# A change to a kernel

A Trainium2 kernel in raw Bass. Each change is traced through the code before it is run; then its result is given, and at the end why.

## The inputs

From the reference program:

~~~python
kernel_name = 'mk_dlrm_tower_d1_rec_r8_e66ad3'
~~~

The reference program's inputs, by name, type and shape:

~~~text
r_dense_features: float32 [2048, 128]
ids: int32 [2048, 26]
tbl_0: float32 [12500, 128]
tbl_1: float32 [1250, 128]
tbl_2: float32 [1250, 128]
tbl_3: float32 [1250, 128]
tbl_4: float32 [1000, 128]
tbl_5: float32 [1000, 128]
tbl_6: float32 [1250, 128]
tbl_7: float32 [12500, 128]
tbl_8: float32 [12500, 128]
tbl_9: float32 [125000, 128]
tbl_10: float32 [12500, 128]
tbl_11: float32 [1000, 128]
tbl_12: float32 [1250, 128]
tbl_13: float32 [1000, 128]
tbl_14: float32 [12500, 128]
tbl_15: float32 [12500, 128]
tbl_16: float32 [1000, 128]
tbl_17: float32 [1250, 128]
tbl_18: float32 [1000, 128]
tbl_19: float32 [12500, 128]
tbl_20: float32 [1000, 128]
tbl_21: float32 [1250, 128]
tbl_22: float32 [1000, 128]
tbl_23: float32 [1000, 128]
tbl_24: float32 [12500, 128]
tbl_25: float32 [1250, 128]
W_top1: float32 [607, 512]
b_top1: float32 [512]
W_top2: float32 [512, 256]
b_top2: float32 [256]
W_top3: float32 [256, 1]
~~~

## The kernel

This version passes the check below.

~~~python
from contextlib import ExitStack
import concourse.bass as bass
from concourse import mybir
F32 = mybir.dt.float32
I32 = mybir.dt.int32
U32 = mybir.dt.uint32
F32R = mybir.dt.float32r
ALU = mybir.AluOpType
ACT = mybir.ActivationFunctionType
B, D, F = 2048, 128, 26
C = F + 1
T = 128
PAIR = 2 * T
NP = B // PAIR
N1, N2 = 512, 256
QUAD = 4
GS = T // 4
COLS = 2
EACH = 4 // COLS
WIDE = 128 // COLS
BLK = EACH * C
BLKC = EACH * F
GB = 8
NG = GS // GB
NH = NG // 2
RISE = WIDE * (COLS - 1) + BLK
HALF = C // 2
RPC = 9
KP = RPC * HALF
NCH = C * HALF // KP
M1, M2 = N1 // 128, N2 // 128
SEL = 9
VS = 1000
VC = -(-VS // 128)
VP = VS // VC
SPRAY = VP // 16 * 16
STAGES = 2 * BLKC * GS // (VC * D)
RING = 3
EARLY = 2
FIRST = 3
PARTS = (0, 2, 5, SEL)
NGATHER = F - SEL
QUADS = [range(k, min(k + QUAD, NGATHER)) for k in range(0, NGATHER, QUAD)]
NQ = len(QUADS)
HIGH = -(1 << 12)
def feature_order(sizes):
    last = [n for n in range(F) if sizes[n] == VS][-SEL:]
    return [n for n in range(F) if n not in last] + last
def pair_rows():
    rows = [C * p + k for p in range(C - 1) for k in range(HALF)]
    return rows + list(range(HALF, 2 * HALF))
def selections(q, first, second):
    if first:
        starts = [0] + [FIRST + p * (SEL - FIRST) // (NQ - 1) for p in range(NQ)]
        return range(starts[q], starts[q + 1])
    n, early = NQ, EARLY if second else 1
    if not second:
        q, n = q - 1, n - 1
        if q < 0:
            return range(0)
    return range(early + q * (SEL - early) // n, early + (q + 1) * (SEL - early) // n)
def program(nc, x_t, ids, ids_t, tables, w_dense, w_pairs, b1, w2, b2, w3, out):
    ctx = ExitStack()
    with ctx:
        def sb(name, shape, dt=F32):
            return ctx.enter_context(nc.sbuf_tensor(name, shape, dt))
        def ps(name):
            return ctx.enter_context(nc.psum_tensor(name, [128, 512], F32))
        def sem(name):
            return ctx.enter_context(nc.semaphore(name))
        square = nc.dram_tensor("square", (C * F, PAIR), F32, kind="Internal").ap()
        ident = sb("ident", [128, 128])
        index = sb("index", [T, 2 * NP * F], I32)
        rows = [sb(f"rows{a}", [T, NGATHER, D]) for a in range(2)]
        feats = [sb(f"feats{a}", [D, GS, 4, C]) for a in range(2)]
        both_prods = sb("prods", [128, 2 * BLKC * GS])
        prods = [both_prods[:, a * BLKC * GS:(a + 1) * BLKC * GS].rearrange("p (c g) -> p c g", c=BLKC)
                 for a in range(2)]
        piece = [both_prods[:, k * VC * D:(k + 1) * VC * D].rearrange("p (c d) -> p c d", c=VC)
                 for k in range(STAGES)]
        pairs = sb("pairs", [KP, NCH, PAIR])
        ids_all = [sb(f"ids_all{b}", [128, SEL, PAIR], I32) for b in range(2)]
        row_of = sb("row_of", [128, VC], I32)
        onehot = [sb(f"onehot{k}", [128, VC, PAIR], F32R) for k in range(RING)]
        high = [sb(f"high{k}", [128, VC, D], F32R) for k in range(SEL)]
        low = [sb(f"low{k}", [128, VC, D], F32R) for k in range(SEL)]
        dense = sb("dense", [D, B])
        h1 = sb("h1", [128, M1, PAIR])
        h2 = sb("h2", [128, M2, PAIR])
        wdense = sb("wdense", [D, N1])
        wagain = h1.rearrange("p m s -> p (m s)")[:, 0:N1]
        wpairs = sb("wpairs", [KP, NCH, N1])
        w2s = sb("w2s", [128, M1, N2])
        w3s = sb("w3s", [128, M2])
        b1s = sb("b1s", [128, M1])
        b2s = sb("b2s", [128, M2])
        y = sb("y", [T, B // T])
        p_turn = [ps(f"p_turn{k}") for k in range(2)]
        p_pair = ctx.enter_context(nc.psum_tensor("p_gram", [128, 2, 512], F32))
        p_gram = [p_pair[:, k, :] for k in range(2)]
        masked = p_pair.rearrange("p b (c d) -> p (b c) d", d=D)
        p_sel = [ps(f"p_sel{k}") for k in range(2)]
        p_mlp = ps("p_mlp")
        p_rows = ps("p_rows")
        def bank1(m, tail):
            return (p_turn + p_sel)[m] if tail else p_mlp
        def bank2(m, tail):
            return p_gram[m] if tail else p_mlp
        s_zero = sem("s_zero")
        s_ident = sem("s_ident")
        s_row_of = sem("s_row_of")
        s_rows_kept = sem("s_rows_kept")
        s_dense = sem("s_dense")
        s_weights = sem("s_weights")
        s_wdense = sem("s_wdense")
        s_table = [sem(f"s_table{k}") for k in range(SEL)]
        s_masked = sem("s_masked")
        s_high = sem("s_high")
        s_low = sem("s_low")
        s_index = sem("s_index")
        s_rows = [[sem(f"s_rows{a}_{q}") for q in range(NQ)] for a in range(2)]
        s_turned = sem("s_turned")
        s_feats = sem("s_feats")
        s_fdense = sem("s_fdense")
        s_ids_all = [sem(f"s_ids_all{b}") for b in range(2)]
        s_first_ids = [sem(f"s_first_ids{n}") for n in range(len(PARTS) - 2)] + [s_ids_all[0]]
        s_onehot = sem("s_onehot")
        s_sel = sem("s_sel")
        s_fsel = sem("s_fsel")
        s_gram = sem("s_gram")
        s_prods = sem("s_prods")
        s_stored = [sem(f"s_stored{a}") for a in range(2)]
        s_pairs = sem("s_pairs")
        s_last = [sem(f"s_last{c}") for c in range(NCH)]
        s_h1 = sem("s_h1")
        s_h1r = sem("s_h1r")
        s_h2 = sem("s_h2")
        s_h2r = sem("s_h2r")
        s_y = sem("s_y")
        s_yr = sem("s_yr")
        s_out = sem("s_out")
        s_passed = sem("s_passed")
        def store_quarter(queue, a, js):
            for j in js:
                dst = square.rearrange("(f g) s -> f g s", g=F)
                lo = a * T + j * GS
                at, part = WIDE * (j // EACH) + C * (j % EACH), F * (j % EACH)
                queue.dma_start(dst[:, :, lo:lo + GS], prods[a][at:at + C, part:part + F, :]).then_inc(s_stored[a], 16)
        def load_chunks(queue, tiles, chunks):
            at, n = tiles[0] * T, len(tiles) * T
            for c in chunks:
                done = s_last[min(c, NCH - 1)] if tiles == (1,) else s_pairs
                k = min(RPC, C - 1 - c * RPC)
                if c < NCH:
                    src = bass.AP(square.tensor, C * RPC * c * PAIR + at,
                                  [[C * PAIR, k], [PAIR, HALF], [1, n]])
                    queue.dma_start(pairs[0:k * HALF, c, at:at + n], src).then_inc(done, 16)
                else:
                    src = bass.AP(square.tensor, HALF * PAIR + at, [[PAIR, HALF], [1, n]])
                    queue.dma_start(pairs[KP - HALF:KP, NCH - 1, at:at + n], src).then_inc(done, 16)
        block = ctx.enter_context(nc.Block())
        @block.sync
        def _(sp):
            def load_ids_all(i, b):
                src = ids_t[bass.ds(i, 1), :].to_broadcast([128, SEL * PAIR])
                sp.dma_start(ids_all[b].rearrange("p k s -> p (k s)"), src).then_inc(s_ids_all[b], 16)
            def load_first_ids(n):
                ks = slice(PARTS[n], PARTS[n + 1])
                src = ids_t[0:1, ks.start * PAIR:ks.stop * PAIR].to_broadcast([128, (ks.stop - ks.start) * PAIR])
                sp.dma_start(ids_all[0][:, ks, :].rearrange("p k s -> p (k s)"), src)\
                  .then_inc(s_first_ids[n], 16)
            def load_weights():
                sp.dma_start(wdense[:, :], w_dense[0, :, :]).then_inc(s_weights, 16)
                sp.dma_start(wagain, w_dense[1, :, :]).then_inc(s_weights, 16)
                sp.dma_start(wpairs[:, :, :], w_pairs.rearrange("c p n -> p c n")).then_inc(s_weights, 16)
                sp.dma_start(w2s[:, :, :], w2.rearrange("(k p) n -> p k n", p=128)).then_inc(s_weights, 16)
                sp.dma_start(w3s[:, :], w3).then_inc(s_weights, 16)
                sp.dma_start(b1s[:, :], b1).then_inc(s_weights, 16)
                sp.dma_start(b2s[:, :], b2).then_inc(s_weights, 16)
            sp.dma_start(index[:, :], ids).then_inc(s_index, 16)
            load_first_ids(0)
            for k in range(SEL):
                t = tables[F - 1 - k].rearrange("(p c) d -> p c d", c=VC)
                raw = piece[k % STAGES]
                if k >= STAGES:
                    sp.wait_ge(s_low, k - STAGES + 1)
                for p in (slice(0, SPRAY), slice(SPRAY, VP)):
                    sp.dma_start(raw[p, :, :], t[p, :, :]).then_inc(s_table[k], 16)
                if k < 2:
                    load_first_ids(k + 1)
                if k == 4:
                    load_ids_all(1, 1)
                if k == 1:
                    sp.dma_start(dense[:, 0:PAIR], x_t[:, 0:PAIR]).then_inc(s_dense, 16)
            def store(i, a, first=False, js=range(4)):
                sp.wait_ge(s_prods, (2 * i + a + 1) * NG)
                sp.sem_inc(s_passed, 1)
                if a == 0 and not first:
                    sp.wait_ge(s_pairs, 64 * i)
                store_quarter(sp, a, js)
            def read_back(i, tiles, first=False, chunks=range(NCH + 1)):
                for a in tiles:
                    sp.wait_ge(s_stored[a], 64 * i + 64)
                    sp.sem_inc(s_passed, 1)
                if not first:
                    sp.wait_ge(s_h1, M1 * i)
                load_chunks(sp, tiles, chunks)
            def pair(i, b, first=False, second=False, last=False, late=False):
                if not first:
                    store(i - 1, 1, first=second)
                    read_back(i - 1, (0, 1), first=second)
                if first:
                    sp.dma_start(dense[:, PAIR:B], x_t[:, PAIR:B]).then_inc(s_dense, 16)
                store(i, 0, first=first)
                if not (last or late):
                    sp.wait_ge(s_onehot, SEL * (i + 1))
                    sp.sem_inc(s_passed, 1)
                    load_ids_all(i + 2, b)
                if first:
                    load_weights()
                if last:
                    read_back(i, (0,))
            pair(0, 0, first=True)
            pair(1, 1, second=True)
            with sp.Fori(1, NP // 2 - 1) as h:
                for b in range(2):
                    pair(2 * h + b, b)
            pair(NP - 2, 0, late=True)
            pair(NP - 1, 1, last=True)
            store(NP - 1, 1, js=(0, 1))
            read_back(NP - 1, (1,), chunks=(0, 1))
            sp.wait_ge(s_yr, NP + 1)
            sp.dma_start(out, y[:, :]).then_inc(s_out, 16)
            sp.wait_ge(s_out, 16)
        @block.gpsimd
        def _(pool):
            def pair(i, first=False):
                for a in range(2):
                    for q, quad in enumerate(QUADS):
                        if not first:
                            pool.wait_ge(s_turned, NQ * (2 * i - 2 + a) + q + 1)
                            pool.sem_inc(s_passed, 1)
                        for f in quad:
                            pool.indirect_dma_start(
                                out=rows[a][:, f, :], out_offset=None, in_=tables[f],
                                in_offset=bass.IndirectOffsetOnAxis(
                                    ap=index[:, (2 * i + a) * F + f:(2 * i + a) * F + f + 1].bitcast(U32), axis=0),
                            ).then_inc(s_rows[a][q], 16)
            pool.iota(row_of[:, :], pattern=[[1, VC]], base=0, channel_multiplier=VC).then_inc(s_row_of, 1)
            pool.wait_ge(s_zero, 1)
            pool.affine_select(out=ident[:, :], in_=ident[:, :], compare_op=ALU.not_equal, fill=1.0,
                               base=0, pattern=[[-1, 128]], channel_multiplier=1).then_inc(s_ident, 1)
            pool.wait_ge(s_index, 16)
            pair(0, first=True)
            for i in range(1, NP):
                pair(i)
        @block.tensor
        def _(pe):
            def turn(i, a, q, first=False):
                n = NQ * (2 * i + a) + q
                quad = QUADS[q]
                pe.wait_ge(s_rows[a][q], 16 * len(quad) * (i + 1))
                if not (first and a == 0 and q < 2):
                    pe.wait_ge(s_feats, n - 1)
                for k, f in enumerate(quad):
                    mm = pe.transpose(p_turn[(NQ * a + q) % 2][:, k * T:k * T + T], rows[a][:, f, :],
                                      ident[:, :])
                mm.then_inc(s_turned, 1)
            def select(i, k, first=False, second=False):
                n = SEL * i + k
                pe.wait_ge(s_onehot, n + 1)
                if first or second:
                    pe.wait_ge(s_high, k + 1)
                    pe.wait_ge(s_low, k + 1)
                if not (first and k < 2):
                    pe.wait_ge(s_fsel, n - 1 if SEL % 2 == 0 or k > 0 else n)
                for c in range(VC):
                    hot = onehot[k % RING][0:VP, c, :]
                    for part in (high, low):
                        mm = pe.matmul(p_sel[k % 2][:, 0:PAIR], part[k][0:VP, c, :], hot,
                                       start=(c == 0 and part is high),
                                       stop=(c == VC - 1 and part is low))
                mm.then_inc(s_sel, 1)
            def gram(i, a, banks):
                t = 2 * i + a
                if 0 in banks:
                    pe.wait_ge(s_feats, NQ * (t + 1))
                    pe.wait_ge(s_fsel, SEL * (i + 1))
                    pe.wait_ge(s_fdense, t + 1)
                for b in banks:
                    n = NG * t + b
                    if not (isinstance(n, int) and n < 2):
                        pe.wait_ge(s_prods, n - 1)
                    for k in range(GB):
                        for tile in range(COLS):
                            js = slice(EACH * tile, EACH * tile + EACH)
                            group = feats[a][:, GB * b + k, js, :].rearrange("d j f -> d (j f)")
                            mm = pe.matmul(p_gram[b % 2][WIDE * tile:WIDE * tile + BLK, BLKC * k:BLKC * k + BLKC], group,
                                           feats[a][:, GB * b + k, js, 1:C], start=True, stop=True)
                    mm.then_inc(s_gram, 1)
            def layer1(i, m, first=False):
                if m >= 1:
                    pe.wait_ge(s_h1r, M1 * i + m)
                elif not first:
                    pe.wait_ge(s_yr, i)
                cols = slice(128 * m, 128 * m + 128)
                pe.matmul(bank1(m, False)[:, 0:PAIR], wdense[:, cols], dense[:, bass.ds(i * PAIR, PAIR)],
                          start=True, stop=False)
                if m == 0:
                    pe.wait_ge(s_pairs, 64 * (i + 1))
                for c in range(NCH):
                    mm = pe.matmul(bank1(m, False)[:, 0:PAIR], wpairs[:, c, cols], pairs[:, c, :],
                                   start=False, stop=(c == NCH - 1))
                mm.then_inc(s_h1, 1)
            def layer1_dense(tile):
                for m in range(M1):
                    pe.matmul(bank1(m, True)[:, 0:T], wdense[:, 128 * m:128 * m + 128],
                              dense[:, tile * T:tile * T + T], start=True, stop=False)
            def layer1_pairs(own, last=False):
                for c in range(NCH):
                    if last:
                        pe.wait_ge(s_last[c], 32 if c == NCH - 1 else 16)
                    elif c == 0:
                        pe.wait_ge(s_pairs, 64 * NP)
                    for m in range(M1):
                        mm = pe.matmul(bank1(m, True)[:, 0:T], wpairs[:, c, 128 * m:128 * m + 128],
                                       pairs[:, c, own], start=False, stop=(c == NCH - 1))
                        if c == NCH - 1:
                            mm.then_inc(s_h1, 1)
            def layer2(u, own, blocks=range(M2), tail=False):
                if not tail:
                    pe.wait_ge(s_h1r, M1 * (u + 1))
                for m in blocks:
                    if not tail and m >= 1:
                        pe.wait_ge(s_h2r, M2 * u + m)
                    for k in range(M1):
                        if tail and m == 0:
                            pe.wait_ge(s_h1r, M1 * u + k + 1)
                        mm = pe.matmul(bank2(m, tail)[:, 0:own.stop - own.start],
                                       w2s[:, k, 128 * m:128 * m + 128], h1[:, k, own],
                                       start=(k == 0), stop=(k == M1 - 1))
                    mm.then_inc(s_h2, 1)
            def layer3(u, own):
                for a in range(own.start // T, own.stop // T):
                    for k in range(M2):
                        if a == own.start // T and (k == 0 or own.stop - own.start == T):
                            pe.wait_ge(s_h2r, M2 * u + (k + 1 if own.stop - own.start == T else M2))
                        mm = pe.matmul(p_mlp[:, a:a + 1], h2[:, k, a * T:a * T + T], w3s[:, k:k + 1],
                                       start=(k == 0), stop=(k == M2 - 1))
                mm.then_inc(s_y, 1)
            both = slice(0, PAIR)
            def pair(i, first=False, second=False, last=False):
                if second:
                    gram(0, 1, range(NG))
                for q in range(NQ):
                    if first:
                        for k in selections(q, first, second):
                            select(i, k, first, second)
                    turn(i, 0, q, first)
                    if q < 2 and not (first or second):
                        gram(i - 1, 1, range(NH * q, NH * q + (NH + 1) // 2))
                        if q == 0:
                            select(i, 0)
                        gram(i - 1, 1, range(NH * q + (NH + 1) // 2, NH * q + NH))
                    for k in selections(q, first, second) if not first else ():
                        select(i, k, first, second)
                if second:
                    pe.wait_ge(s_weights, 112)
                    pe.wait_ge(s_wdense, 1)
                    pe.wait_ge(s_dense, 32)
                for q in range(NQ):
                    turn(i, 1, q, first)
                    if q < 2:
                        for m in range(2 * q, 2 * q + 2):
                            if not first:
                                layer1(i - 1, m, first=second)
                            gram(i, 0, range(NH * m // 2, NH * (m + 1) // 2))
                    if first and q < EARLY:
                        select(1, q, second=True)
                    if q in (2, 3) and not first:
                        layer2(i - 1, both, (q - 2,))
                    if q == NQ - 1 and not (first or last):
                        layer3(i - 1, both)
            pe.wait_ge(s_ident, 1)
            pair(0, first=True)
            pair(1, second=True)
            with pe.Fori(2, NP - 1) as i:
                pair(i)
            pair(NP - 1, last=True)
            gram(NP - 1, 1, range(NG))
            layer1_dense(2 * (NP - 1))
            layer3(NP - 2, both)
            layer1_pairs(slice(0, T))
            pe.wait_ge(s_prods, 2 * NP * NG)
            layer2(NP - 1, slice(0, T), tail=True)
            layer1_dense(2 * NP - 1)
            pe.wait_ge(s_yr, NP - 1)
            layer3(NP - 1, slice(0, T))
            layer1_pairs(slice(T, PAIR), last=True)
            layer2(NP, slice(T, PAIR), tail=True)
            pe.wait_ge(s_yr, NP)
            layer3(NP, slice(T, PAIR))
        @block.scalar
        def _(act):
            def keep(i, a, q, first=False):
                quad = QUADS[q]
                act.wait_ge(s_turned, NQ * (2 * i + a) + q + 1)
                dst = feats[a][:, :, :, 1 + quad[0]:1 + quad[-1] + 1].rearrange("d g j f -> d f j g")
                src = p_turn[(NQ * a + q) % 2][:, 0:len(quad) * T].rearrange("d (f j g) -> d f j g", j=4, g=GS)
                nc.scalar.activation(dst, src, ACT.Copy).then_inc(s_feats, 1)
            def high_bits(k):
                act.wait_ge(s_masked, k + 1)
                nc.scalar.activation(high[k][0:VP, :, :], masked[0:VP, :, :], ACT.Copy).then_inc(s_high, 1)
            def keep_dense(i, a):
                src = dense[:, bass.ds((2 * i + a) * T, T)].rearrange("d (j g) -> d j g", j=4)
                nc.scalar.activation(feats[a][:, :, :, 0].rearrange("d g j -> d j g"), src,
                                     ACT.Copy).then_inc(s_fdense, 1)
            def keep_selected(i, k, first=False):
                f = C - 1 - k
                if k == 0 and not first:
                    act.wait_ge(s_gram, NG * 2 * i)
                act.wait_ge(s_sel, SEL * i + k + 1)
                for a in range(2):
                    src = p_sel[k % 2][:, a * T:a * T + T].rearrange("d (j g) -> d j g", j=4)
                    ins = nc.scalar.activation(feats[a][:, :, :, f].rearrange("d g j -> d j g"), src, ACT.Copy)
                ins.then_inc(s_fsel, 1)
            def keep_prods(i, a, banks, first=False):
                t = 2 * i + a
                if first:
                    act.wait_ge(s_low, SEL)
                if banks[0] == 0 and not first:
                    act.wait_ge(s_stored[a], 64 * i)
                for b in banks:
                    act.wait_ge(s_gram, NG * t + b + 1)
                    src = p_gram[b % 2][0:RISE, 0:GB * BLKC].rearrange("p (g c) -> p c g", g=GB)
                    nc.scalar.activation(prods[a][0:RISE, :, GB * b:GB * b + GB], src, ACT.Copy)\
                      .then_inc(s_prods, 1)
            def pair(i, first=False, second=False):
                if not first:
                    act.wait_ge(s_gram, NG * (2 * i - 1))
                keep_dense(i, 0)
                if second:
                    keep_prods(0, 1, range(NG), first=True)
                for q in range(NQ):
                    if first:
                        for k in selections(q, first, second):
                            if k + 2 < SEL:
                                high_bits(k + 2)
                            keep_selected(i, k, first)
                    keep(i, 0, q, first)
                    if not (first or second) and q < 2:
                        keep_prods(i - 1, 1, range(NH * q, NH * q + NH))
                    if second and q == 0:
                        for k in range(EARLY):
                            keep_selected(i, k)
                    if q == 1 and not (first or second):
                        keep_selected(i, 0)
                    for k in selections(q, first, second) if not first else ():
                        keep_selected(i, k, first)
                keep_dense(i, 1)
                for q in range(NQ):
                    keep(i, 1, q, first)
                    if q < 2:
                        keep_prods(i, 0, range(NH * q, NH * q + NH), first=first)
            for k in range(2):
                high_bits(k)
            act.wait_ge(s_dense, 16)
            pair(0, first=True)
            act.wait_ge(s_dense, 32)
            pair(1, second=True)
            with act.Fori(2, NP) as i:
                pair(i)
            keep_prods(NP - 1, 1, range(NG))
            act.wait_ge(s_prods, 2 * NP * NG)
            store_quarter(act, 1, (2, 3))
            act.wait_ge(s_stored[1], 64 * NP)
            load_chunks(act, (1,), (2, 3))
        @block.vector
        def _(dve):
            def split_high(k):
                dve.wait_ge(s_table[k], 32)
                if k > 0:
                    dve.wait_ge(s_low, k)
                raw = piece[k % STAGES]
                nc.vector.tensor_scalar(masked[0:VP, :, :].bitcast(I32), raw[0:VP, :, :].bitcast(I32),
                                        HIGH, None, ALU.bitwise_and).then_inc(s_masked, 1)
            def split_low(k):
                dve.wait_ge(s_masked, k + 1)
                dve.wait_ge(s_high, k + 1)
                raw = piece[k % STAGES]
                nc.vector.tensor_tensor(low[k][0:VP, :, :], raw[0:VP, :, :], masked[0:VP, :, :],
                                        ALU.subtract).then_inc(s_low, 1)
            def make_onehot(i, b, k, first=False):
                if first and k in PARTS:
                    dve.wait_ge(s_first_ids[PARTS.index(k)], 16)
                elif k == 0:
                    dve.wait_ge(s_ids_all[b], 16 * (i // 2 + 1) if isinstance(i, int) else 8 * (i - b) + 16)
                if k >= RING:
                    dve.wait_ge(s_sel, SEL * i + k - RING + 1)
                elif k == 0 and not first:
                    dve.wait_ge(s_sel, SEL * i)
                at = ids_all[b][:, k, :]
                at = bass.AP(at.tensor, at.offset, [list(at.ap[0]), [0, VC], [1, PAIR]])
                of = p_rows[:, 0:VC].bitcast(I32)
                of = bass.AP(of.tensor, of.offset, [list(of.ap[0]), [1, VC], [0, PAIR]])
                nc.vector.tensor_tensor(onehot[k % RING][:, :, :], at, of, ALU.is_equal).then_inc(s_onehot, 1)
            def relu1(u, own, m, tail=False):
                dve.wait_ge(s_h1, M1 * u + m + 1)
                nc.vector.tensor_scalar(h1[:, m, own], bank1(m, tail)[:, 0:own.stop - own.start],
                                        b1s[:, m:m + 1], 0.0, ALU.add, ALU.max).then_inc(s_h1r, 1)
            def relu2(u, own, m, tail=False):
                dve.wait_ge(s_h2, M2 * u + m + 1)
                nc.vector.tensor_scalar(h2[:, m, own], bank2(m, tail)[:, 0:own.stop - own.start],
                                        b2s[:, m:m + 1], 0.0, ALU.add, ALU.max).then_inc(s_h2r, 1)
            def result(u, tile, own):
                own = slice(own.start // T, own.stop // T)
                dve.wait_ge(s_y, u + 1)
                nc.vector.tensor_copy(y[:, bass.ds(tile, own.stop - own.start)], p_mlp[:, own])\
                         .then_inc(s_yr, 1)
            nc.vector.memset(ident[:, :], 0.0).then_inc(s_zero, 1)
            dve.wait_ge(s_row_of, 1)
            nc.vector.tensor_copy(p_rows[:, 0:VC].bitcast(I32), row_of[:, :]).then_inc(s_rows_kept, 1)
            dve.wait_ge(s_rows_kept, 1)
            make_onehot(0, 0, 0, first=True)
            for k in range(SEL):
                split_high(k)
                if k + 1 < SEL:
                    make_onehot(0, 0, k + 1, first=True)
                split_low(k)
            def pair(i, b, second=False, last=False):
                own = slice(0, PAIR)
                for k in range(RING, SEL):
                    make_onehot(i, b, k)
                if second:
                    dve.wait_ge(s_weights, 112)
                    nc.vector.tensor_tensor(wdense[:, :], wdense[:, :], wagain, ALU.add)\
                             .then_inc(s_wdense, 1)
                for m in range(M1):
                    relu1(i - 1, own, m)
                    if m % 2 == 1 and not last:
                        make_onehot(i + 1, 1 - b, m // 2)
                for m in range(M2):
                    relu2(i - 1, own, m)
                result(i - 1, 2 * (i - 1), own)
                if not last:
                    for k in range(M1 // 2, RING):
                        make_onehot(i + 1, 1 - b, k)
            for k in range(RING):
                make_onehot(1, 1, k)
            pair(1, 1, second=True)
            with dve.Fori(1, NP // 2 - 1) as h:
                for b in range(2):
                    pair(2 * h + b, b)
            pair(NP - 2, 0)
            pair(NP - 1, 1, last=True)
            for a in range(2):
                own = slice(a * T, a * T + T)
                for m in range(M1):
                    relu1(NP - 1 + a, own, m, tail=True)
                for m in range(M2):
                    relu2(NP - 1 + a, own, m, tail=True)
                result(NP - 1 + a, 2 * (NP - 1) + a, own)
def kernel(**inputs):
    import numpy as np
    import concourse.bacc as bacc
    from concourse.bass_utils import run_bass_kernel_spmd
    w1 = np.asarray(inputs["W_top1"])
    order = feature_order([inputs[f"tbl_{n}"].shape[0] for n in range(F)])
    place = [0] + [1 + n for n in order]
    f, g = np.triu_indices(C, k=1)
    row_of = {(int(p), int(q)): D + n for n, (p, q) in enumerate(zip(f, g))}
    rows = [row_of[tuple(sorted((place[r // F], place[r % F + 1])))] for r in pair_rows()]
    ids = np.asarray(inputs["ids"])[:, order]
    arrays = {
        "in_x_t": np.ascontiguousarray(np.asarray(inputs["r_dense_features"]).T),
        "in_ids": np.ascontiguousarray(ids.reshape(2 * NP, T, F).transpose(1, 0, 2).reshape(T, 2 * NP * F)),
        "in_ids_t": np.ascontiguousarray(ids.T[:F - 1 - SEL:-1].reshape(SEL, NP, PAIR).transpose(1, 0, 2)
                                         .reshape(NP, SEL * PAIR)),
        "in_w_dense": np.ascontiguousarray(np.stack([w1[0:D], w1[D + len(f):]])),
        "in_w_pairs": np.ascontiguousarray(w1[rows].reshape(NCH, KP, N1)),
        "in_b1": np.ascontiguousarray(np.asarray(inputs["b_top1"]).reshape(M1, 128).T),
        "in_w2": np.ascontiguousarray(inputs["W_top2"]),
        "in_b2": np.ascontiguousarray(np.asarray(inputs["b_top2"]).reshape(M2, 128).T),
        "in_w3": np.ascontiguousarray(np.asarray(inputs["W_top3"]).reshape(M2, 128).T),
    }
    for n in range(F):
        arrays[f"in_table_{n}"] = np.ascontiguousarray(inputs[f"tbl_{order[n]}"])
    nc = bacc.Bacc("TRN2", target_bir_lowering=False, num_devices=1)
    ap = {k: nc.dram_tensor(k, a.shape, mybir.dt.from_np(a.dtype), kind="ExternalInput").ap()
          for k, a in arrays.items()}
    out = nc.dram_tensor("out_y", (T, B // T), F32, kind="ExternalOutput").ap()
    program(nc, ap["in_x_t"], ap["in_ids"], ap["in_ids_t"], [ap[f"in_table_{n}"] for n in range(F)],
            ap["in_w_dense"], ap["in_w_pairs"], ap["in_b1"], ap["in_w2"], ap["in_b2"], ap["in_w3"],
            out)
    r = run_bass_kernel_spmd(nc, [arrays], core_ids=[0])
    return np.ascontiguousarray(r.results[0]["out_y"].T).reshape(B, 1)
~~~

## The check

Each version is built for the chip and then run in the instruction-level simulator with its race detector on. The run must end, and the outputs must be finite and agree with the reference within bounds. A version can fail by a data race, a semaphore race, a deadlock, NaN or inf, wrong values, a read of memory that it has not written, or a refusal by the build. The simulator fills memory that was never written with NaN and refuses most reads of bytes that still belong to an earlier tile.

## Change 1, to the kernel above

~~~diff
--- before.py
+++ after.py
@@ -34,7 +34,8 @@
 VC = -(-VS // 128)
 VP = VS // VC
 SPRAY = VP // 16 * 16
-STAGES = 2 * BLKC * GS // (VC * D)
+RAW = 6
+ORDER = list(range(RAW, SEL)) + list(range(RAW))
 RING = 3
 EARLY = 2
 FIRST = 3
@@ -76,9 +77,13 @@
         both_prods = sb("prods", [128, 2 * BLKC * GS])
         prods = [both_prods[:, a * BLKC * GS:(a + 1) * BLKC * GS].rearrange("p (c g) -> p c g", c=BLKC)
                  for a in range(2)]
-        piece = [both_prods[:, k * VC * D:(k + 1) * VC * D].rearrange("p (c d) -> p c d", c=VC)
-                 for k in range(STAGES)]
-        pairs = sb("pairs", [KP, NCH, PAIR])
+        pairs_h2 = sb("pairs_h2", [128, (NCH + M2) * PAIR])
+        pairs = pairs_h2[0:KP, 0:NCH * PAIR].rearrange("p (c s) -> p c s", c=NCH)
+        h2 = pairs_h2[:, NCH * PAIR:].rearrange("p (m s) -> p m s", m=M2)
+        weights = sb("weights", [128, (NCH + 1) * N1 + M1 * N2])
+        wpairs = weights[0:KP, 0:NCH * N1].rearrange("p (c n) -> p c n", c=NCH)
+        wdense = weights[:, NCH * N1:(NCH + 1) * N1]
+        w2s = weights[:, (NCH + 1) * N1:].rearrange("p (k n) -> p k n", k=M1)
         ids_all = [sb(f"ids_all{b}", [128, SEL, PAIR], I32) for b in range(2)]
         row_of = sb("row_of", [128, VC], I32)
         onehot = [sb(f"onehot{k}", [128, VC, PAIR], F32R) for k in range(RING)]
@@ -86,19 +91,20 @@
         low = [sb(f"low{k}", [128, VC, D], F32R) for k in range(SEL)]
         dense = sb("dense", [D, B])
         h1 = sb("h1", [128, M1, PAIR])
-        h2 = sb("h2", [128, M2, PAIR])
-        wdense = sb("wdense", [D, N1])
-        wagain = h1.rearrange("p m s -> p (m s)")[:, 0:N1]
-        wpairs = sb("wpairs", [KP, NCH, N1])
-        w2s = sb("w2s", [128, M1, N2])
+        masked = h1.rearrange("p m s -> p (m s)").rearrange("p (c d) -> p c d", c=VC)
+        wagain = pairs_h2[:, NCH * PAIR:]
         w3s = sb("w3s", [128, M2])
         b1s = sb("b1s", [128, M1])
         b2s = sb("b2s", [128, M2])
         y = sb("y", [T, B // T])
+        spare = sb("spare", [128, VC * D])
+        homes = [both_prods[:, k * VC * D:(k + 1) * VC * D] for k in range(3)]
+        homes += [pairs_h2[:, 0:VC * D], weights[:, 0:VC * D], weights[:, VC * D:2 * VC * D],
+                  weights[:, 2 * VC * D:], dense[:, B - VC * D:], spare[:, :]]
+        piece = [homes[ORDER.index(k)].rearrange("p (c d) -> p c d", c=VC) for k in range(SEL)]
         p_turn = [ps(f"p_turn{k}") for k in range(2)]
         p_pair = ctx.enter_context(nc.psum_tensor("p_gram", [128, 2, 512], F32))
         p_gram = [p_pair[:, k, :] for k in range(2)]
-        masked = p_pair.rearrange("p b (c d) -> p (b c) d", d=D)
         p_sel = [ps(f"p_sel{k}") for k in range(2)]
         p_mlp = ps("p_mlp")
         p_rows = ps("p_rows")
@@ -110,8 +116,10 @@
         s_ident = sem("s_ident")
         s_row_of = sem("s_row_of")
         s_rows_kept = sem("s_rows_kept")
+        s_first_dense = sem("s_first_dense")
         s_dense = sem("s_dense")
         s_weights = sem("s_weights")
+        s_late = sem("s_late")
         s_wdense = sem("s_wdense")
         s_table = [sem(f"s_table{k}") for k in range(SEL)]
         s_masked = sem("s_masked")
@@ -170,28 +178,32 @@
                 sp.dma_start(ids_all[0][:, ks, :].rearrange("p k s -> p (k s)"), src)\
                   .then_inc(s_first_ids[n], 16)
             def load_weights():
+                sp.wait_ge(s_low, ORDER.index(2) + 1)
+                sp.sem_inc(s_passed, 1)
                 sp.dma_start(wdense[:, :], w_dense[0, :, :]).then_inc(s_weights, 16)
                 sp.dma_start(wagain, w_dense[1, :, :]).then_inc(s_weights, 16)
                 sp.dma_start(wpairs[:, :, :], w_pairs.rearrange("c p n -> p c n")).then_inc(s_weights, 16)
-                sp.dma_start(w2s[:, :, :], w2.rearrange("(k p) n -> p k n", p=128)).then_inc(s_weights, 16)
                 sp.dma_start(w3s[:, :], w3).then_inc(s_weights, 16)
                 sp.dma_start(b1s[:, :], b1).then_inc(s_weights, 16)
                 sp.dma_start(b2s[:, :], b2).then_inc(s_weights, 16)
+            def load_late():
+                sp.wait_ge(s_low, SEL)
+                sp.sem_inc(s_passed, 1)
+                sp.dma_start(w2s[:, :, :], w2.rearrange("(k p) n -> p k n", p=128)).then_inc(s_late, 16)
+                sp.dma_start(dense[:, B - VC * D:], x_t[:, B - VC * D:]).then_inc(s_late, 16)
             sp.dma_start(index[:, :], ids).then_inc(s_index, 16)
             load_first_ids(0)
             for k in range(SEL):
                 t = tables[F - 1 - k].rearrange("(p c) d -> p c d", c=VC)
-                raw = piece[k % STAGES]
-                if k >= STAGES:
-                    sp.wait_ge(s_low, k - STAGES + 1)
+                raw = piece[k]
                 for p in (slice(0, SPRAY), slice(SPRAY, VP)):
                     sp.dma_start(raw[p, :, :], t[p, :, :]).then_inc(s_table[k], 16)
                 if k < 2:
                     load_first_ids(k + 1)
-                if k == 4:
-                    load_ids_all(1, 1)
                 if k == 1:
-                    sp.dma_start(dense[:, 0:PAIR], x_t[:, 0:PAIR]).then_inc(s_dense, 16)
+                    sp.dma_start(dense[:, 0:PAIR], x_t[:, 0:PAIR]).then_inc(s_first_dense, 16)
+            load_ids_all(1, 1)
+            sp.dma_start(dense[:, PAIR:B - VC * D], x_t[:, PAIR:B - VC * D]).then_inc(s_dense, 16)
             def store(i, a, first=False, js=range(4)):
                 sp.wait_ge(s_prods, (2 * i + a + 1) * NG)
                 sp.sem_inc(s_passed, 1)
@@ -209,8 +221,8 @@
                 if not first:
                     store(i - 1, 1, first=second)
                     read_back(i - 1, (0, 1), first=second)
-                if first:
-                    sp.dma_start(dense[:, PAIR:B], x_t[:, PAIR:B]).then_inc(s_dense, 16)
+                if second:
+                    load_late()
                 store(i, 0, first=first)
                 if not (last or late):
                     sp.wait_ge(s_onehot, SEL * (i + 1))
@@ -266,12 +278,25 @@
                     mm = pe.transpose(p_turn[(NQ * a + q) % 2][:, k * T:k * T + T], rows[a][:, f, :],
                                       ident[:, :])
                 mm.then_inc(s_turned, 1)
+            def select_raw(k):
+                pe.wait_ge(s_table[k], 32)
+                pe.wait_ge(s_onehot, k + 1)
+                if k >= 2:
+                    pe.wait_ge(s_fsel, k - 1)
+                for c in range(VC):
+                    mm = pe.matmul(p_sel[k % 2][:, 0:PAIR], piece[k][0:VP, c, :],
+                                   onehot[k % RING][0:VP, c, :].bitcast(F32),
+                                   start=(c == 0), stop=(c == VC - 1))
+                mm.then_inc(s_sel, 1)
             def select(i, k, first=False, second=False):
                 n = SEL * i + k
+                if first and k < RAW:
+                    select_raw(k)
+                    return
                 pe.wait_ge(s_onehot, n + 1)
                 if first or second:
-                    pe.wait_ge(s_high, k + 1)
-                    pe.wait_ge(s_low, k + 1)
+                    pe.wait_ge(s_high, ORDER.index(k) + 1)
+                    pe.wait_ge(s_low, ORDER.index(k) + 1)
                 if not (first and k < 2):
                     pe.wait_ge(s_fsel, n - 1 if SEL % 2 == 0 or k > 0 else n)
                 for c in range(VC):
@@ -365,9 +390,9 @@
                     for k in selections(q, first, second) if not first else ():
                         select(i, k, first, second)
                 if second:
-                    pe.wait_ge(s_weights, 112)
+                    pe.wait_ge(s_weights, 96)
                     pe.wait_ge(s_wdense, 1)
-                    pe.wait_ge(s_dense, 32)
+                    pe.wait_ge(s_dense, 16)
                 for q in range(NQ):
                     turn(i, 1, q, first)
                     if q < 2:
@@ -377,6 +402,8 @@
                             gram(i, 0, range(NH * m // 2, NH * (m + 1) // 2))
                     if first and q < EARLY:
                         select(1, q, second=True)
+                    if q == 2 and second:
+                        pe.wait_ge(s_late, 32)
                     if q in (2, 3) and not first:
                         layer2(i - 1, both, (q - 2,))
                     if q == NQ - 1 and not (first or last):
@@ -409,7 +436,7 @@
                 src = p_turn[(NQ * a + q) % 2][:, 0:len(quad) * T].rearrange("d (f j g) -> d f j g", j=4, g=GS)
                 nc.scalar.activation(dst, src, ACT.Copy).then_inc(s_feats, 1)
             def high_bits(k):
-                act.wait_ge(s_masked, k + 1)
+                act.wait_ge(s_masked, ORDER.index(k) + 1)
                 nc.scalar.activation(high[k][0:VP, :, :], masked[0:VP, :, :], ACT.Copy).then_inc(s_high, 1)
             def keep_dense(i, a):
                 src = dense[:, bass.ds((2 * i + a) * T, T)].rearrange("d (j g) -> d j g", j=4)
@@ -427,7 +454,7 @@
             def keep_prods(i, a, banks, first=False):
                 t = 2 * i + a
                 if first:
-                    act.wait_ge(s_low, SEL)
+                    act.wait_ge(s_low, 3)
                 if banks[0] == 0 and not first:
                     act.wait_ge(s_stored[a], 64 * i)
                 for b in banks:
@@ -441,10 +468,11 @@
                 keep_dense(i, 0)
                 if second:
                     keep_prods(0, 1, range(NG), first=True)
+                    high_bits(4)
                 for q in range(NQ):
                     if first:
                         for k in selections(q, first, second):
-                            if k + 2 < SEL:
+                            if RAW <= k + 2 < SEL:
                                 high_bits(k + 2)
                             keep_selected(i, k, first)
                     keep(i, 0, q, first)
@@ -453,21 +481,23 @@
                     if second and q == 0:
                         for k in range(EARLY):
                             keep_selected(i, k)
+                        high_bits(5)
                     if q == 1 and not (first or second):
                         keep_selected(i, 0)
                     for k in selections(q, first, second) if not first else ():
                         keep_selected(i, k, first)
                 keep_dense(i, 1)
                 for q in range(NQ):
+                    if first and q != 3:
+                        high_bits(min(q, 3))
                     keep(i, 1, q, first)
                     if q < 2:
                         keep_prods(i, 0, range(NH * q, NH * q + NH), first=first)
-            for k in range(2):
-                high_bits(k)
+            act.wait_ge(s_first_dense, 16)
+            pair(0, first=True)
             act.wait_ge(s_dense, 16)
-            pair(0, first=True)
-            act.wait_ge(s_dense, 32)
             pair(1, second=True)
+            act.wait_ge(s_late, 32)
             with act.Fori(2, NP) as i:
                 pair(i)
             keep_prods(NP - 1, 1, range(NG))
@@ -479,15 +509,17 @@
         def _(dve):
             def split_high(k):
                 dve.wait_ge(s_table[k], 32)
-                if k > 0:
-                    dve.wait_ge(s_low, k)
-                raw = piece[k % STAGES]
+                if k != ORDER[0]:
+                    dve.wait_ge(s_low, ORDER.index(k))
+                raw = piece[k]
                 nc.vector.tensor_scalar(masked[0:VP, :, :].bitcast(I32), raw[0:VP, :, :].bitcast(I32),
                                         HIGH, None, ALU.bitwise_and).then_inc(s_masked, 1)
             def split_low(k):
-                dve.wait_ge(s_masked, k + 1)
-                dve.wait_ge(s_high, k + 1)
-                raw = piece[k % STAGES]
+                dve.wait_ge(s_masked, ORDER.index(k) + 1)
+                dve.wait_ge(s_high, ORDER.index(k) + 1)
+                if k < RAW:
+                    dve.wait_ge(s_sel, k + 1)
+                raw = piece[k]
                 nc.vector.tensor_tensor(low[k][0:VP, :, :], raw[0:VP, :, :], masked[0:VP, :, :],
                                         ALU.subtract).then_inc(s_low, 1)
             def make_onehot(i, b, k, first=False):
@@ -521,18 +553,22 @@
             dve.wait_ge(s_row_of, 1)
             nc.vector.tensor_copy(p_rows[:, 0:VC].bitcast(I32), row_of[:, :]).then_inc(s_rows_kept, 1)
             dve.wait_ge(s_rows_kept, 1)
-            make_onehot(0, 0, 0, first=True)
-            for k in range(SEL):
+            for k in range(RAW):
+                make_onehot(0, 0, k, first=True)
+            for k in range(RAW, SEL):
                 split_high(k)
-                if k + 1 < SEL:
-                    make_onehot(0, 0, k + 1, first=True)
+                make_onehot(0, 0, k, first=True)
                 split_low(k)
             def pair(i, b, second=False, last=False):
                 own = slice(0, PAIR)
                 for k in range(RING, SEL):
+                    if second and k < RAW:
+                        split_high(k)
                     make_onehot(i, b, k)
+                    if second and k < RAW:
+                        split_low(k)
                 if second:
-                    dve.wait_ge(s_weights, 112)
+                    dve.wait_ge(s_weights, 96)
                     nc.vector.tensor_tensor(wdense[:, :], wdense[:, :], wagain, ALU.add)\
                              .then_inc(s_wdense, 1)
                 for m in range(M1):
@@ -546,7 +582,9 @@
                     for k in range(M1 // 2, RING):
                         make_onehot(i + 1, 1 - b, k)
             for k in range(RING):
+                split_high(k)
                 make_onehot(1, 1, k)
+                split_low(k)
             pair(1, 1, second=True)
             with dve.Fori(1, NP // 2 - 1) as h:
                 for b in range(2):
~~~

### Trace

1. The diff, hunk by hunk.
- Constants: `STAGES` is dropped; `RAW = 6` and `ORDER = [6,7,8,0,1,2,3,4,5]` are added.
- Buffers: `pairs`+`h2` become views of `pairs_h2` (1280 words); `wpairs`, `wdense`, `w2s` become views of `weights` (3072 words); `masked` moves from PSUM `p_pair` to `h1`; `wagain` moves to `pairs_h2[:, 768:1280]`; `spare` is new; there are nine `homes`.
- Semaphores: `s_first_dense` and `s_late` are added.
- SP: `load_weights` is gated on `s_low`, `load_late` is new, table loads lose their wait, and `dense` comes in three pieces.
- PE: `select_raw` is new; `s_weights` is 96, `s_dense` 16, `s_late` 32.
- ACT: `high_bits` moves; `keep_prods` waits `s_low` 3.
- DVE: splits follow `ORDER`; tables 0..5 are split beside the one-hots of pair 1.

2. Space, in bytes per partition: ident 512, index 1664, rows 17408, feats 27648, prods 13312, pairs_h2 5120, weights 12288, ids_all 18432, row_of 32, onehot 24576, high 36864, low 36864, dense 8192, h1 4096, small tensors 96, spare 4096. The sum is 211200. The Trainium skill's SBUF page gives about 208 KiB usable, so about 1,600 remain. It fits by that figure.

3. Homes. Tables 6,7,8 go to prods words 0..3071 of 3328. Table 0 goes to `pairs_h2[0:1024]`, tables 1 and 2 to `weights[0:2048]`, table 3 to `weights[2048:3072]` (exactly `w2s`), table 4 to `dense[:, 1024:2048]`, table 5 to `spare`. `masked` is 4*256 = 1024 = 8*128 words of `h1`. The shapes agree.

4. Are homes overwritten too soon? `load_weights` waits `s_low` 6, so tables 6,7,8,0,1,2 are split. `split_low(k)` for k<6 also waits `s_sel >= k+1`, so the PE's raw read of that home is behind it. `wagain` overlaps table 0's words 768..1023, covered by the same 6. `read_back(0)` into `pairs` follows on SP. `load_late` waits `s_low` 9 before `w2s` and the upper `dense`. Prods are guarded by `act.wait_ge(s_low, 3)`: tables 6,7,8. Each overwrite has its wait.

5. `masked` in `h1`: `split_high` waits `s_low >= ORDER.index(k)`, and `split_low` waits ACT's `s_high`. The first `relu1(0,0)` waits `s_h1`, produced after the PE passed `select(1,5)`, which waits `s_low >= 9`. No split is still using `h1` by then.

6. Deadlock in the first pair? ACT runs keep_selected 0..3, then high 6, keep 4, high 7, keep 5, high 8, keep 6. `high_bits(7)` needs `split_low(6)`, behind `make_onehot(0,0,6)` with `s_sel >= 4`. Select 3 needs `s_fsel >= 2`, already given. `high_bits(8)` needs `split_low(7)`, behind onehot 7 (`s_sel >= 5`); select 4 needs `s_fsel >= 3`. DVE then reaches `split_low(8)` after `s_sel >= 6`; select 5 needs `s_fsel >= 4`. It advances.

7. The second half: ACT does high 0, 1, 2 at q=0,1,2 and high 3 at q=4. DVE's `make_onehot(1,1,0)` needs `s_sel >= 9` and `ids_all[1]`, loaded without a wait. `select(1,0)` needs onehot 10, high 4, low 4; onehot 13 needs `s_sel` 10. In pair 1, high 4 follows `keep_prods(0,1)`; high 5 needs `s_low` 8, behind onehot 14 with `s_sel` 11, that is `select(1,1)`, already issued. Onehot 15 needs `s_sel` 12, and `select(1,2)` needs `s_fsel` 10, given by keep_selected(1,0) before high 5. No cycle appears; SP's `s_low` 9 wait sits on a chain that does not need SP's later work.

8. Counts: six weight DMAs make 96; late has two, 32; `s_dense` has one, 16. Does the PE know `dense[:, 0:PAIR]` landed? It waits `s_fdense`, posted by ACT after `s_first_dense`, so the order is transitive. Columns from 1024 are first read after `s_late`.

9. Operands of `select_raw`: fp32 stationary [125,128], one-hot viewed as fp32 [125,256], out 256 words in one bank, start/stop over 8 chunks. It waits `s_table[k]`, onehot and, from k=2, `s_fsel`. Legal on the lines shown.

10. Removed code: what else did the PSUM `masked` do? Formerly `split_high` wrote `masked[0:VP, :, :]`, with `masked = p_pair.rearrange("p b (c d) -> p (b c) d", d=D)`: partitions 0..124, all 1024 words of both p_gram banks. That write is now in `h1`.

11. Who writes p_gram before its first read now? `gram(0,0,..)` writes `p_gram[b % 2][WIDE * tile:WIDE * tile + BLK, ...]` with WIDE 64, BLK 54: partitions 0..53 and 64..117, columns 0..415. Partitions 54..63 are written by no matmul. `bank2` uses p_gram only in the tail, and `p_turn`, `p_sel`, `p_mlp`, `p_rows` are other tensors.

12. Who reads them? `keep_prods(0,0,(0,1),first=True)` reads `p_gram[b % 2][0:RISE, 0:GB * BLKC]`, RISE = 64+54 = 118, so partitions 0..117, columns 0..415, gap 54..63 included. Does a matmul fill its quadrant's idle partitions? The Trainium skill's PSUM page says the bit is set on inactive partitions of a written quadrant and the data is untouched. So ten partitions hold the NaN fill at the first evacuation.

13. Does the NaN reach an output? `store_quarter` takes rows at 0, 27, 64, 91, 27 rows each: 0..53 and 64..117. The gap rows stay in prods and go nowhere. The fault is thus the read itself: ACT's first `keep_prods` takes in PSUM bytes that no instruction wrote.

14. Weighing: steps 4 to 9 close the reuse, counting and ordering questions. Step 12 fails on every schedule, at the first `keep_prods` of pair 0, since no other writer of partitions 54..63 precedes it. The forecast is an unwritten-memory read; a report of NaN on the way is the nearest alternative, as the fill is NaN.

Verdict before the run: it reads memory that it has not written, or goes out of bounds (chance of passing: 7 in 100).

### Result

The version read memory that it had not written, or went out of bounds.

~~~text
RuntimeError: Attempt to read data for psum tensor p_gram (id: 3) accessed memory that's partially uninitialized
~~~

## Trying a fix

Steps 10 to 12 found this fault. The message's `p_gram` is the tensor behind `p_pair`; its unwritten part is partitions 54..63, read by the first `keep_prods`. A single zero fill, completed before the first `s_onehot` increment, replaces the lost writer and leaves `masked` in `h1`.

~~~diff
--- before.py
+++ after.py
@@ -552,6 +552,7 @@
             nc.vector.memset(ident[:, :], 0.0).then_inc(s_zero, 1)
             dve.wait_ge(s_row_of, 1)
+            nc.vector.memset(p_pair[:, :, :], 0.0).then_inc(s_rows_kept, 1)
             nc.vector.tensor_copy(p_rows[:, 0:VC].bitcast(I32), row_of[:, :]).then_inc(s_rows_kept, 1)
-            dve.wait_ge(s_rows_kept, 1)
+            dve.wait_ge(s_rows_kept, 2)
             for k in range(RAW):
                 make_onehot(0, 0, k, first=True)
~~~

The fill covers all of `p_pair`. DVE waits for both increments of `s_rows_kept` before `make_onehot(0, 0, 0)`, and the PE waits `s_onehot` in `select_raw(0)` before any `gram`, so the matmuls follow the fill. No other wait uses that semaphore, and no space is added. The remaining risk is a fault in the shared homes or in pair 1 that the first message hid; the recounted waits show no cycle, so passing is likely. Chance of passing: 87 in 100.

The patched version passed the check.

The run confirms that with the fill the unwritten read is gone and no hidden fault shows; the patched version was not run on a chip. The patch cures the fault: the fill writes partitions 54..63 before the first `keep_prods` reads them. Those rows are never stored, so the fill changes no output. The first one-hot now waits for the fill. "its unwritten part is partitions 54..63" is too narrow: 118..127 and columns 416..511 were unwritten too, but not read. By the code, evacuating each column tile's 54 rows separately in `keep_prods`, with still one `s_prods` increment per bank, would also remove the read; this was not run.

## Why change 1 failed

The deciding rule, no read of unwritten memory, comes from the stated check and the message. Before the change, each `split_high` wrote `masked[0:VP, :, :]` over both banks ahead of the first `gram`, which protected the wide read as a side effect. The code indicates that only the checker objects: the gap rows never leave `prods`. Change 1 was not run on a chip.

The trace in hindsight. The forecast was right, by the right cause, and steps 10 to 12 decided it. Step 13 confined the damage to rows that are not stored. The recounts hold: 211200 bytes of SBUF, homes of 1024 words, `s_weights` 96, `s_late` 32. The pass of the patched version, which adds one memset and raises the wait on `s_rows_kept` to 2, bears out in the simulator the closings on space, buffer reuse and deadlock.

To carry over. When a scratch view is moved off a tensor, check whether its writes were the only ones to cover bytes that a later read of that tensor takes in, such as the partitions between two matmul tiles in a wide evacuation.
